# Four-layer styled convolution stack with linear layers and low-rank adapters

A Trainium2 kernel in raw Bass, and a series of changes to it. Each change is traced through the code, then its result is given.

`setup_program` builds style tables, folded weights and adapter factors and begins the first phase. `main_program` then walks 32 phases (four iterations of four layers for two sample groups), convolving phase `n` while the linear layer of phase `m = n - 1` finishes. The tensor engine writes eight PSUM banks, `bank_a` and `bank_b`, which convolutions, transposes, adapter products and linear sums share in turn. The scalar and vector engines evacuate them, Pool scales inputs and weights, and the sync queue moves data. Nothing is scheduled automatically: counted semaphores such as `lin_done`, `x_ready`, `y2_ends` and `raw_ready` order the reuse of banks and buffers between engines.

## The inputs

The reference program's inputs, by name, type and shape:

~~~text
x: float32 [128, 32, 512]
cond_512: float32 [128, 64]
L0_cond_weights: float32 [4, 32, 32, 3]
L0_cond_biases: float32 [4, 32]
L0_cond_mod_w: float32 [4, 32, 64]
L0_cond_mod_b: float32 [4, 32]
L0_ffn_W: float32 [512, 512]
L0_ffn_bias: float32 [512]
L0_ffn_A: float32 [16, 16, 512]
L0_ffn_Bf: float32 [16, 512, 16]
L0_ffn_coeffs: float32 [16]
L0_ffn_scales: float32 [16]
L1_cond_weights: float32 [4, 32, 32, 3]
L1_cond_biases: float32 [4, 32]
L1_cond_mod_w: float32 [4, 32, 64]
L1_cond_mod_b: float32 [4, 32]
L1_ffn_W_base: float32 [512, 512]
L1_ffn_b_base: float32 [512]
L1_ffn_W_router: float32 [8, 512]
L1_ffn_lora_A: float32 [8, 16, 512]
L1_ffn_lora_B: float32 [8, 512, 16]
L2_cond_weights: float32 [4, 32, 32, 3]
L2_cond_biases: float32 [4, 32]
L2_cond_mod_w: float32 [4, 32, 64]
L2_cond_mod_b: float32 [4, 32]
L2_ffn_gate: float32 [8, 16]
L2_ffn_kernel: float32 [512, 512]
L2_ffn_bias: float32 [512]
L2_ffn_lora_A: float32 [16, 32, 512]
L2_ffn_lora_B: float32 [16, 512, 32]
L2_ffn_lora_A_shared: float32 [32, 512]
L2_ffn_lora_B_shared: float32 [512, 32]
L3_cond_weights: float32 [4, 32, 32, 3]
L3_cond_biases: float32 [4, 32]
L3_cond_mod_w: float32 [4, 32, 64]
L3_cond_mod_b: float32 [4, 32]
L3_ffn_W_up: float32 [512, 512]
L3_ffn_gate_w: float32 [4, 512]
L3_ffn_expert_bias: float32 [4]
L3_ffn_lora_A: float32 [4, 8, 512]
L3_ffn_lora_B: float32 [4, 512, 8]
~~~

## The kernel

This version passes the check below. Parts that the changes do not touch are left out, as marked.

~~~python
from contextlib import ExitStack
import numpy as np
import concourse.bass as bass
from concourse import mybir
SAMPLES, CH, LEN = 128, 32, 512
LAYERS, CONVS, TAPS, STYLE = 4, 4, 3, 64
P = 128
ROWS = P // CH
GROUP = ROWS * ROWS
GROUPS = SAMPLES // GROUP
ITERS = GROUPS // 2
KB = LEN // P
HALO = LEN + 2
E1, R1 = 8, 16
R2 = 32
E3, R3 = 4, 8
SCALE = 1.0 / float(np.sqrt(CH * TAPS ** 2))
EPS = 1e-08
Z1 = E1 * R1 + 2 * E1
Z23 = 2 * R2
LORA1_SCALE = 2.0
LOWEST = -3.0e38
F32 = mybir.dt.float32
F32R = mybir.dt.float32r
PASSES = ((0, 0), (0, 1), (1, 0))
ALU = mybir.AluOpType
ACT = mybir.ActivationFunctionType
AX = mybir.AxisListType
T_A, T_A2, T_B, T_B2, T_S = 0, CONVS, CONVS + 1, CONVS + 2, CONVS + 4
T_E = T_S + 1
KINDS = T_E + 4
GF = 2 * ROWS
RAW, TAPS_V, GHOSTS = 2 * TAPS - 1, 2 * TAPS + 2, 2
PAIRS_V = ((3, 0), (1, 1), (5, -1))
PAD = 2
ON_ACT, ON_DVE = (0, 2), (1, 3)
DOWN = (
# ... lines 38 to 40 left out
DOWN_FACTORS = (0.125, 0.375)
# ... lines 42 to 51 left out
def conv0_tiles(pe, banks, keep, l):
    for t in range(TAPS):
        for d in range(ROWS):
            for r in range(ROWS):
                rows, c = slice(CH * r, CH * (r + 1)), (r + d) % ROWS
                last = pe.matmul(banks[r][CH * c:CH * (c + 1)], keep["cw"][rows, 0, l, t],
                                 keep["xs"][rows, (r + c) % ROWS, t:t + LEN],
                                 start=(t == 0), stop=(t == TAPS - 1), skip_group_check=True)
    return last
# ... lines 61 to 84 left out
def setup_program(nc, ctx, io, keep, scratch):
    def sb(name, shape, dt=F32):
        return ctx.enter_context(nc.sbuf_tensor(name, shape, dt))
    def sem(name):
        return ctx.enter_context(nc.semaphore(name))
    LK = LAYERS * CONVS
    GR = GROUPS * ROWS
# ... lines 92 to 99 left out
    SIDES = (0, 1, 3, 2, 2)
# ... lines 101 to 106 left out
    BIASES = LAYERS * 3 * 2 * GR
# ... lines 108 to 112 left out
    DN = LAYERS * TAPS * CH
# ... lines 114 to 170 left out
    def column(kind, r):
        return table[:, 0, 0, kind, r:r + 1]
    with nc.Block() as block:
        @block.sync
        def _(sp):
# ... lines 176 to 178 left out
            ):
                sp.dma_start(dst, src).then_inc(loaded[name], 16)
            for b in range(ROWS):
                sp.dma_start(keep["x_in"][:, b], io["x"][0][:, b]).then_inc(keep["x_loaded"][b], 16)
            for name, dst, src in (("coeffs", coeffs[:], io["coeffs"]), ("scales", scales[:], io["scales"]),
                                   ("b0", b0, io["b0"]), ("a0", a0, io["a0"]),
                                   ("w0", w0[:], io["w"][:, 0])):
                sp.dma_start(dst, src).then_inc(loaded[name], 16)
            sp.wait_ge(square_ready, 1)
            sp.wait_ge(scale_ready, 1)
            for name, dst, src in (("a1", a1, io["a1"][:, :, 0:P]), ("b1", b1, io["b1"])):
                sp.dma_start(dst, src).then_inc(loaded[name], 16)
            sp.wait_ge(keep["c0_done"], 1)
            for name, dst, src in (("w2", w2[:], io["w"][:, 2]), ("b2", b2[:], io["b2"]), ("a2", a2[:], io["a2"])):
                sp.dma_start(dst, src).then_inc(loaded[name], 16)
            sp.wait_ge(keep["xb_ready"], ROWS)
            for b in range(ROWS):
                sp.dma_start(keep["x_in"][:, b], io["x"][1][:, b]).then_inc(keep["x_loaded"][b], 16)
            sp.wait_ge(w2_ready, KB)
            sp.dma_start(scratch["w2"], w2[:]).then_inc(w2_out, 16)
# ... lines 199 to 207 left out
            sp.wait_ge(w2_out, 16)
        @block.scalar
        def _(act):
            a = nc.scalar
            for name, dst, src in (
                ("gate", gate_t[:], io["gate_t"]), ("delta", delta[:], io["delta"]),
                ("as2", as2[:], io["as2"]), ("bs2", bs2[:], io["bs2"]),
                ("r1", r1[:], io["a1"][:, :, P:]), ("a3", a3[:], io["a3"]),
            ):
                act.dma_start(dst, src).then_inc(loaded[name], 16)
            for j in range(len(PASSES)):
                act.dma_start(b3[E3 * R3 * j:E3 * R3 * (j + 1)], io["b3"]).then_inc(loaded["b3"], 16)
            n = 0
            for dst, src in (
                (keep["ident"][:], io["ident"]), (keep["iota"][:], io["iota"]),
                (keep["ob"][:], io["ob"]), (keep["eb3"][:], io["eb3"]), (keep["cb3"][:], io["cb3"]),
            ):
                act.dma_start(dst, src).then_inc(kept, 16)
                n += 1
            act.wait_ge(loaded["cw"], 16)
            for k in range(CONVS):
                a.activation(sq[:, :, k], cw[:, k], ACT.Square).then_inc(squares, 1)
            act.wait_ge(mod_ready, 3)
            a.activation(mod_sq[:, :, 0:2], mod[:, :, 0:2, 1], ACT.Square)
            a.activation(mod_sq[:, :, 2], mod[:, :, 3, 0], ACT.Square)
            a.activation(mod_sq[:, :, 3:5], mod_v[:, :, 0], ACT.Square).then_inc(square_ready, 1)
            act.wait_ge(var_ready, 1)
            a.activation(root[:], var[:], ACT.Sqrt).then_inc(root_ready, 1)
            def products(n):
                act.wait_ge(keep["pr_done"], n + 1)
                if n:
                    act.wait_ge(keep["wv_ready"], n)
                for r in range(ROWS):
                    a.activation(raw_v[:, r, 1:RAW + 1].rearrange("p k o -> p (k o)"), bank_a[r][:, 0:RAW * CH],
                                 ACT.Copy).then_inc(keep["raw_ready"], 1)
                    a.activation(wv[:, r, TAPS_V:].rearrange("p k o -> p (k o)"),
                                 bank_a[r][:, RAW * CH:(RAW + GHOSTS) * CH], ACT.Copy).then_inc(keep["ghosts_ready"], 1)
            def evacuate_2(u):
                scale, bank = (T_A + 2, T_A2)[u], (bank_b, bank_a)[u]
                act.wait_ge(keep["c2_done"], u + 1)
                for r in ON_ACT:
                    a.activation(y2[u][:, r, 1:LEN + 1], bank[r][:], ACT.Identity, bias=column(T_B2 + u, r),
                                 scale=column(scale, r)).then_inc(keep["y2_act"], 1)
            products(0)
            for p in range(KB):
# ... lines 253 to 258 left out
                act.wait_ge(w0_done, p + 1)
                a.activation(w0_add[:, p], bank_a[p][:], ACT.Copy).then_inc(w0_copied, 1)
            act.wait_ge(bias_done, 1)
            for i in range(2):
                a.activation(bias_2[:, 2 * i:2 * i + 2].rearrange("p l k u f -> p (l k u f)"),
                             bank_a[i][:, 0:2 * 3 * 2 * GR], ACT.Copy).then_inc(bias_copied, 1)
            act.wait_ge(table_ready, 1)
            evacuate_2(0)
# ... lines 267 to 277 left out
            for name, raw, hi, *_ in small:
                act.wait_ge(loaded[name], 16 * (len(PASSES) if name == "b3" else 1))
                a.activation(hi, raw, ACT.Copy).then_inc(small_hi, 1)
            for h in range(2):
# ... lines 282 to 285 left out
        def _(pool):
            g = nc.gpsimd
            def scaled_weights(n):
                if n:
                    pool.wait_ge(keep["pr_done"], n)
                g.tensor_tensor(w2s[:], cw[:, 2, 0].rearrange("p t o -> p (t o)").unsqueeze(1)
                                .broadcast_to((P, ROWS, TAPS * CH)),
                                table[:, 0, 0, T_A + 1, ROWS * n:ROWS * (n + 1)].unsqueeze(2)
                                .broadcast_to((P, ROWS, TAPS * CH)), ALU.mult).then_inc(keep["w2s_ready"], 1)
            def scaled_input(n):
                for b in range(ROWS):
                    pool.wait_ge(keep["x_loaded"][b], 16 * (n + 1))
                    g.tensor_tensor(xs[:, b, 1:LEN + 1], keep["x_in"][:, b],
                                    column(T_S, ROWS * n + b).broadcast_to((P, LEN)),
                                    ALU.mult).then_inc(keep["xs_ready"], 1)
            def blurred(n):
                pool.wait_ge(keep["raw_ready"], ROWS * (n + 1))
                for i, (src, dst, at) in enumerate(((raw_v, sum_v[0], 1), (sum_v[0], sum_v[1], 1), (sum_v[1], wv, 0))):
                    if i:
                        pool.wait_ge(keep["v_sums"], 2 * n + i)
                    count = RAW + 1 + i
                    ins = g.tensor_tensor(dst[:, :, at:at + count].rearrange("p r k o -> p r (k o)"),
                                          src[:, :, 0:count].rearrange("p r k o -> p r (k o)"),
                                          src[:, :, 1:count + 1].rearrange("p r k o -> p r (k o)"), ALU.add)
                    ins.then_inc(keep["v_sums"] if i < 2 else keep["wv_ready"], 1)
            pool.wait_ge(loaded["cw"], 16)
            pool.wait_ge(scale_ready, 1)
            scaled_weights(0)
            pool.wait_ge(pads_zero, 1)
            scaled_input(0)
            pool.wait_ge(loaded["coeffs"], 16)
            pool.wait_ge(loaded["scales"], 16)
            pool.wait_ge(loaded["b0"], 16)
            g.tensor_tensor(mix[:], coeffs[:], scales[:], ALU.mult).then_inc(mix_done, 1)
            pool.wait_ge(mix_done, 1)
# ... lines 321 to 323 left out
            blurred(0)
            pool.wait_ge(loaded["gate"], 16)
            pool.wait_ge(loaded["delta"], 16)
            for kk in range(4):
# ... lines 328 to 341 left out
        def _(dve):
            v = nc.vector
            steps = 0
            def then(ins):
                nonlocal steps
                steps += 1
                ins.then_inc(chain, 1)
                dve.wait_ge(chain, steps)
            def wide(small_, n):
                return small_.unsqueeze(2).broadcast_to((P, small_.shape[1], n))
# ... lines 352 to 370 left out
            def m(k, side):
                return mod[:, :, k, side].rearrange("p l (i c) -> p i l c", i=ITERS)
            def m_v(k, u):
                return mod_v[:, :, k, u].rearrange("p l (i c) -> p i l c", i=ITERS)
            def d(side):
                return demod[:, :, side].rearrange("p l (i c) -> p i l c", i=ITERS)
            def bias(k):
                return conv_b[:, :, k].unsqueeze(1).unsqueeze(3).broadcast_to((P, ITERS, LAYERS, GF))
            S_SIDE = 0
# ... lines 380 to 495 left out
        def _(pe):
# ... lines 497 to 503 left out
            for l in range(LAYERS):
                for k in range(2):
                    for g in range(ROWS):
                        last = pe.matmul(mod_v_ps[CH * g:CH * (g + 1), l, k].rearrange("p u f -> p (u f)"),
                                         mod_w[:, CONVS * l + 2 + k], cond_v[:, g].rearrange("s u f -> s (u f)"),
                                         start=True, stop=True)
            last.then_inc(mod_done, 1)
            pe.wait_ge(sum_ready, 1)
            pe.wait_ge(square_ready, 1)
            for l in range(LAYERS):
                for i, k in enumerate(SIDES):
                    out = var_last_ps[:, l] if i == 4 else var_ps[:, l, i]
                    for r in range(ROWS):
                        rows = slice(CH * r, CH * (r + 1))
                        last = pe.matmul(out[rows], sq[rows, l, k, 0], mod_sq[rows, l, i], start=True, stop=True)
            last.then_inc(var_done, 1)
            pe.wait_ge(up_ready, 1)
            pe.wait_ge(keep["w2s_ready"], 1)
            pe.wait_ge(mod_ready, 3)
            product_tiles(pe, bank_a, keep, 0).then_inc(keep["pr_done"], 1)
            pe.wait_ge(keep["xs_ready"], ROWS)
            pe.wait_ge(pads_zero, 1)
            pe.wait_ge(var_ready, 1)
            conv0_tiles(pe, bank_b, keep, 0).then_inc(keep["c0_done"], 1)
            pe.wait_ge(b0_ready, 2)
            pe.wait_ge(loaded["a0"], 16)
            pe.wait_ge(keep["raw_ready"], ROWS)
            pe.wait_ge(keep["ghosts_ready"], ROWS)
            for p in range(KB):
                for kk in range(2):
                    last = pe.matmul(bank_a[p][:], a0[:, kk, p * P:(p + 1) * P], b0[:, kk], start=(kk == 0), stop=(kk == 1))
                last.then_inc(w0_done, 1)
            pe.wait_ge(bias_w_ready, 1)
            pe.wait_ge(bias_v_ready, 1)
            pe.wait_ge(w0_copied, 2)
            for l in range(LAYERS):
                for kind in range(3):
                    at = (l % 2 * 3 + kind) * 2 * GR
                    for r in range(ROWS):
                        rows = slice(CH * r, CH * (r + 1))
                        last = pe.matmul(bank_a[l // 2][rows, at:at + 2 * GR], bias_w[rows, l, r % 2, kind],
                                         bias_v[rows, l].rearrange("p u f -> p (u f)"), start=True, stop=True)
            last.then_inc(bias_done, 1)
            pe.wait_ge(keep["y0_act"], 2)
            pe.wait_ge(keep["y0_dve"], 2)
# ... lines 549 to 551 left out
            pe.wait_ge(bias_copied, 2)
            conv2_tiles(pe, bank_a, keep, 1).then_inc(keep["c2_done"], 1)
            pe.wait_ge(loaded["as2"], 16)
            pe.wait_ge(loaded["bs2"], 16)
            pe.wait_ge(keep["y2_ends"], 1)
            for p in range(KB):
                pe.matmul(w2_ps[p][:], as2[:, p * P:(p + 1) * P], bs2[:], start=True, stop=True).then_inc(w2_done, 1)
            pe.wait_ge(keep["w2s_ready"], 2)
            pe.wait_ge(keep["y2_ends"], 2)
            product_tiles(pe, bank_a, keep, 0).then_inc(keep["pr_done"], 1)
            pe.wait_ge(gm_ready, 4)
            pe.wait_ge(loaded["a2"], 16)
            pe.wait_ge(loaded["b2"], 16)
            g2 = gmat[:].rearrange("p k b r -> p k (b r)")
            for banks, raw, done, added in ((b2_ps, b2, b2_done, 2), (a2_ps, a2, a2_done, KB)):
                pe.wait_ge(w2_ready, added)
                for h in range(2):
                    for kk in range(4):
                        last = pe.matmul(banks[h][:], g2[:, kk, h * P:(h + 1) * P], raw[:, kk],
                                         start=(kk == 0), stop=(kk == 3))
                    last.then_inc(done, 1)
            pe.wait_ge(down_ready, 1)
            pe.wait_ge(keep["raw_ready"], 2 * ROWS)
            pe.wait_ge(keep["ghosts_ready"], 2 * ROWS)
            for u in range(2):
                down_tiles(pe, bank_a, keep, 0, u).then_inc(keep["dn_done"], 1)
def main_program(nc, ctx, io, keep, scratch):
    def sb(name, shape, dt=F32):
        return ctx.enter_context(nc.sbuf_tensor(name, shape, dt))
    def sem(name):
        return ctx.enter_context(nc.semaphore(name))
# ... lines 583 to 585 left out
    y2, y3 = keep["y2"], keep["y3"]
    y3t = [sb(f"y3t_{part}", [P, KB, GROUP * CH], F32R) for part in ("hi", "lo")]
    z_raw = sb("z_raw", [P, GROUP * CH])
    logits = sb("logits", [P, GROUP * CH])
    z_sum = sb("z_sum", [P, ROWS, Z23])
    z = sb("z", [P, ROWS, P])
    zt = [sb(f"zt_{part}", [P, GROUP * CH], F32R) for part in ("hi", "lo")]
    lg, r_a, r_b, oh, oh2, ex = (sb(n, [P, ROWS, E1]) for n in ("lg", "r_a", "r_b", "oh", "oh2", "ex"))
    m1, m2, ix, den = (sb(n, [P, ROWS]) for n in ("m1", "m2", "ix", "den"))
    w_raw, w_sum = keep["w_raw"], keep["w_sum"]
    w = [[sb(f"w{u}_{part}", [P, KB, LEN], F32R) for part in ("hi", "lo")] for u in range(2)]
    out_tiles = [sb(f"out_tile{u}", [P, LEN]) for u in range(2)]
    ident = keep["ident"]
    bank_a, bank_b = keep["bank_a"], keep["bank_b"]
    z_ps, logit_ps = bank_b[0], bank_b[1]
    zt_ps = bank_a[3]
    lin_ps = [bank_b[2], bank_b[3], bank_b[0], bank_b[1]]
    x_loaded = keep["x_loaded"]
    adapters_loaded = sem("adapters_loaded")
    w_raw_loaded, w_hi, w_lo, w_kept = (sem(n) for n in ("w_raw_loaded", "w_hi", "w_lo", "w_kept"))
    eff_done, w_sum_ready = sem("eff_done"), sem("w_sum_ready")
    w_loaded = [sem(f"w_loaded{u}") for u in range(2)]
    stored = [sem(f"stored{u}") for u in range(2)]
    xs_ready, xb_ready, c2_done, dn_done = (keep[n] for n in ("xs_ready", "xb_ready", "c2_done", "dn_done"))
    tr_done, half_done = sem("tr_done"), sem("half_done")
    c0_done, pr_done, w2s_ready, v_sums, wv_ready, raw_ready, ghosts_ready, y0_act, y0_dve = (
        keep[n] for n in ("c0_done", "pr_done", "w2s_ready", "v_sums", "wv_ready", "raw_ready", "ghosts_ready",
                          "y0_act", "y0_dve"))
    y2_act, y2_dve, y2_ends = (keep[n] for n in ("y2_act", "y2_dve", "y2_ends"))
    y3_act, y3_dve = sem("y3_act"), sem("y3_dve")
    y3t_hi, y3t_ready = sem("y3t_hi"), sem("y3t_ready")
    lin_done, x_ready = sem("lin_done"), sem("x_ready")
    z_done, z_raw_ready, z_turned, exp_in, exp_done, z_ready, zt_done, zt_hi, zt_ready, rchain = (
        sem(n) for n in ("z_done", "z_raw_ready", "z_turned", "exp_in", "exp_done", "z_ready", "zt_done", "zt_hi",
                         "zt_ready", "rchain"))
    STEP = 2 * LAYERS
    PHASES = ITERS * STEP
    EFF = (1, 4)
    def layer(n):
        return n % STEP // 2
    def group(n):
        return 2 * (n // STEP) + n % 2
    def tiles(n, t):
        return ROWS * n + t
    def evacuated(n, t=2):
        return 2 * n + t
    USES = 5
    def use(n):
        return USES * (n // STEP) + (0, 1, 2 + n % 2, 4)[layer(n)]
    MADE = [u for u in range(USES * ITERS) if u < USES or u % USES in (2, 3)]
    MADE_IN = {(0, 1, STEP - 5, STEP - 3, STEP - 2)[u % USES] + STEP * (u // USES): u for u in MADE}
    def made(u, t):
        return KB * MADE.index(u) + t
    def loads(u):
        return sum(1 for v in range(USES, u + 1) if v % 2 == u % 2 and v not in MADE)
    def before(n, layers):
        return sum(1 for i in range(n) if layer(i) in layers)
    def biased(n, t):
        return ROWS * before(n, (0, 1, 2)) + t
    def column(n, kind, r):
        at = ROWS * (n % 2) + r
        return keep["tab"][:, n // STEP, layer(n), kind, at:at + 1]
    def columns(n, kind):
        at = ROWS * (n % 2)
        return keep["tab"][:, n // STEP, layer(n), kind, at:at + ROWS]
    with nc.Block() as block:
        @block.sync
        def _(sp):
            def load_x(G):
                for b in range(ROWS):
                    sp.dma_start(x_in[:, b], io["x"][G][:, b]).then_inc(x_loaded[b], 16)
            def load_adapters(it):
                for g in range(2):
                    for j, (i_a, i_b) in enumerate(PASSES):
                        rows = slice(R2 * j, R2 * (j + 1))
                        sp.dma_start(keep["a2s"][rows, g].bitcast(F32),
                                     scratch["a2"][i_a][2 * it + g]).then_inc(adapters_loaded, 16)
                        sp.dma_start(keep["b2s"][rows, g].bitcast(F32),
                                     scratch["b2"][i_b][2 * it + g]).then_inc(adapters_loaded, 16)
            def load_raw(l):
                src = scratch["w2"] if l == 2 else io["w"][:, l]
                sp.dma_start(w_raw[:], src).then_inc(w_raw_loaded, 16)
            def keep_weights(u, l):
                sp.wait_ge(w_lo, made(u, KB))
                for i in range(2):
                    sp.dma_start(scratch["w"][i, l], w[u % 2][i][:].bitcast(F32)).then_inc(w_kept, 16)
            def load_weights(u, l):
                for i in range(2):
                    sp.dma_start(w[u % 2][i][:].bitcast(F32), scratch["w"][i, l]).then_inc(w_loaded[u % 2], 16)
# ... lines 675 to 679 left out
            for n in range(1, PHASES + 1):
# ... lines 681 to 700 left out
                if n % STEP == STEP - 1 and it + 1 < ITERS:
                    sp.wait_ge(lin_done, tiles(n - 1, 0))
                    sp.wait_ge(w_kept, 32 * 3)
                    load_weights(USES * (it + 1), 0)
# ... lines 705 to 720 left out
            def scaled_weights(n):
                pool.wait_ge(pr_done, n)
                g_.tensor_tensor(w2s[:], keep["cw"][:, 2, layer(n)].rearrange("p t o -> p (t o)").unsqueeze(1)
                                 .broadcast_to((P, ROWS, TAPS * CH)),
                                 columns(n, T_A + 1).unsqueeze(2).broadcast_to((P, ROWS, TAPS * CH)),
                                 ALU.mult).then_inc(w2s_ready, 1)
# ... lines 727 to 764 left out
        def _(act):
            a = nc.scalar
            def evacuate_0(n):
                act.wait_ge(c0_done, n + 1)
                for r in ON_ACT:
                    a.activation(y0[:, r, PAD:PAD + LEN], bank_b[r][:], ACT.Identity, bias=column(n, T_B, r), scale=column(n, T_A, r)).then_inc(y0_act, 1)
            def evacuate_2(n, u):
                scale, bank = (T_A + 2, T_A2)[u], (bank_b, bank_a)[u]
                act.wait_ge(c2_done, 2 * n + u + 1)
                for r in ON_ACT:
                    a.activation(y2[u][:, r, 1:LEN + 1], bank[r][:], ACT.Identity, bias=column(n, T_B2 + u, r), scale=column(n, scale, r)).then_inc(y2_act, 1)
            def evacuate_3(n):
                for u in range(2):
                    act.wait_ge(dn_done, 2 * n + u + 1)
                    r = ON_ACT[u]
                    a.activation(y3[:, r], bank_a[r][:], ACT.Identity, bias=keep["cb3"][:, layer(n):layer(n) + 1], scale=column(n, T_A + 3, r)).then_inc(y3_act, 1)
            def products(n):
                act.wait_ge(pr_done, n + 1)
                act.wait_ge(wv_ready, n)
                for r in range(ROWS):
                    a.activation(raw_v[:, r, 1:RAW + 1].rearrange("p k o -> p (k o)"), bank_a[r][:, 0:RAW * CH],
                                 ACT.Copy).then_inc(raw_ready, 1)
                    a.activation(wv[:, r, TAPS_V:].rearrange("p k o -> p (k o)"),
                                 bank_a[r][:, RAW * CH:(RAW + GHOSTS) * CH], ACT.Copy).then_inc(ghosts_ready, 1)
            def turned(m):
                for k in range(KB):
                    act.wait_ge(tr_done, tiles(m, k + 1))
                    a.activation(y3t[0][:, k], bank_a[k][:], ACT.Copy).then_inc(y3t_hi, 1)
            def adapter(m):
                l = layer(m)
                if l in (1, 3):
                    act.wait_ge(z_done, before(m, (1, 3)) + 1)
                if l == 1:
                    a.activation(z_raw[:], z_ps[:], ACT.Copy)
                    a.activation(logits[0:2 * E1], logit_ps[0:2 * E1], ACT.Copy).then_inc(z_raw_ready, 1)
                elif l == 3:
                    a.activation(z_raw[:], z_ps[:], ACT.Copy).then_inc(z_raw_ready, 1)
            def exponentials(m):
                if layer(m) == 1:
                    act.wait_ge(exp_in, before(m, (1,)) + 1)
                    a.activation(ex[:], r_a[:], ACT.Exp).then_inc(exp_done, 1)
            def adapter_turned(m):
                if layer(m) in (1, 3):
                    rows = E1 * R1 if layer(m) == 1 else len(PASSES) * E3 * R3
                    act.wait_ge(zt_done, before(m, (1, 3)) + 1)
                    a.activation(zt[0][0:rows], zt_ps[0:rows], ACT.Copy).then_inc(zt_hi, 1)
            def weights_hi(u):
                raw = w_raw
                if u % USES in (2, 3):
                    raw = w_sum
                    act.wait_ge(w_sum_ready, KB * (2 * (u // USES) + u % USES - 1))
                    act.wait_ge(lin_done, tiles(STEP * (u // USES) + 2 * (u % USES - 1), 0))
                    if u < USES:
                        act.wait_ge(w_kept, 32 * (u - 1))
                else:
                    if u:
                        act.wait_ge(w_raw_loaded, 16 * (u - (u == 4)))
                    if u == 4:
                        act.wait_ge(lin_done, tiles(STEP - 3, 0))
                for k in range(KB):
                    a.activation(w[u % 2][0][:, k], raw[:, k], ACT.Copy).then_inc(w_hi, 1)
# ... lines 826 to 845 left out
        def _(dve):
            v = nc.vector
            steps = 0
            def then(ins):
                nonlocal steps
                steps += 1
                ins.then_inc(rchain, 1)
                dve.wait_ge(rchain, steps)
            def evacuate_0(n):
                dve.wait_ge(c0_done, n + 1)
                for r in ON_DVE:
                    v.tensor_scalar(y0[:, r, PAD:PAD + LEN], bank_b[r][:], column(n, T_A, r), column(n, T_B, r),
                                    ALU.mult, ALU.add).then_inc(y0_dve, 1)
            def evacuate_2(n, u):
                scale, bank = (T_A + 2, T_A2)[u], (bank_b, bank_a)[u]
                dve.wait_ge(c2_done, 2 * n + u + 1)
                for r in ON_DVE:
                    v.tensor_scalar(y2[u][:, r, 1:LEN + 1], bank[r][:], column(n, scale, r), column(n, T_B2 + u, r),
                                    ALU.mult, ALU.add).then_inc(y2_dve, 1)
                dve.wait_ge(y2_dve, tiles(n, 2 * u + 2))
                dve.wait_ge(y2_act, tiles(n, 2 * u + 2))
                ends = y2[u][:, :, 1:LEN + 1:LEN - 1]
                at = ROWS * (n % 2)
                v.tensor_tensor(ends, ends, keep["tab"][:, n // STEP, layer(n), T_E + 2 * u:T_E + 2 * u + 2, at:at + ROWS]
                                .rearrange("p e r -> p r e"), ALU.add).then_inc(y2_ends, 1)
            def evacuate_3(n):
                for u in range(2):
                    dve.wait_ge(dn_done, 2 * n + u + 1)
                    r = ON_DVE[u]
                    v.tensor_scalar(y3[:, r], bank_a[r][:], column(n, T_A + 3, r), keep["cb3"][:, layer(n):layer(n) + 1],
                                    ALU.mult, ALU.add).then_inc(y3_dve, 1)
            def turned(m):
                for k in range(KB):
                    dve.wait_ge(y3t_hi, tiles(m, k + 1))
                    v.tensor_tensor(y3t[1][:, k], bank_a[k][:], y3t[0][:, k].bitcast(F32),
                                    ALU.subtract).then_inc(y3t_ready, 1)
            def residual(m, b):
                l, g = layer(m), m % 2
                dve.wait_ge(lin_done, tiles(m, b + 1 if l in (1, 3) else b // 2 * 2 + 2))
                if l < LAYERS - 1:
                    dve.wait_ge(xb_ready, biased(m, b + 1))
                    result = x[g][:, b]
                else:
                    result = out_tiles[b % 2][:]
                    if group(m) or b >= 2:
                        dve.wait_ge(stored[b % 2], 16 * (2 * group(m) + b // 2))
                v.tensor_tensor(result, lin_ps[b][:], x[g][:, b], ALU.add).then_inc(x_ready, 1)
            def wide(small, e):
                return small[:].unsqueeze(2).broadcast_to((P, ROWS, e))
            def best(scores, e, mask, top):
                iota = keep["iota"][:, 0:e].unsqueeze(1).broadcast_to((P, ROWS, e))
                then(v.tensor_reduce(top[:], scores, AX.X, ALU.max))
                then(v.tensor_tensor(r_b[:, :, 0:e], scores, wide(top, e), ALU.is_equal))
                then(v.tensor_tensor(r_b[:, :, 0:e], r_b[:, :, 0:e], iota, ALU.mult))
                then(v.tensor_reduce(ix[:], r_b[:, :, 0:e], AX.X, ALU.min))
                then(v.tensor_tensor(mask[:, :, 0:e], wide(ix, e), iota, ALU.is_equal))
            def gated(m):
# ... lines 903 to 938 left out
                ins.then_inc(z_ready, 1)
            def effective(m, half):
                if m % STEP not in EFF:
                    return
                e = 2 * (m // STEP) + EFF.index(m % STEP)
                dve.wait_ge(w_raw_loaded, 16 * (2 if m < STEP else 4))
                if e:
                    u = USES * ((e - 1) // 2) + 2 + (e - 1) % 2
                    dve.wait_ge(w_lo, made(u, KB))
                for k in (2 * half, 2 * half + 1):
                    dve.wait_ge(eff_done, KB * e + k + 1)
                    v.tensor_tensor(w_sum[:, k], bank_b[k][:], w_raw[:, k], ALU.add).then_inc(w_sum_ready, 1)
            def adapter_turned(m):
                l = layer(m)
                if l in (1, 3):
                    rows = slice(0, E1 * R1) if l == 1 else slice(2 * E3 * R3, 3 * E3 * R3)
                    dve.wait_ge(zt_hi, before(m, (1, 3)) + 1)
                    v.tensor_tensor(zt[1 if l == 1 else 0][rows], zt_ps[rows], zt[0][rows].bitcast(F32),
                                    ALU.subtract).then_inc(zt_ready, 1)
# ... lines 958 to 983 left out
        def _(pe):
            def conv0(n):
                if n >= 2:
                    pe.wait_ge(x_ready, tiles(n - 2, ROWS))
                    if (n - 2) % STEP in EFF:
                        pe.wait_ge(w_sum_ready, summed(n - 2) + KB)
                pe.wait_ge(xs_ready, tiles(n, ROWS))
                conv0_tiles(pe, bank_b, keep, layer(n)).then_inc(c0_done, 1)
            def products(n):
                pe.wait_ge(w2s_ready, n + 1)
                pe.wait_ge(y2_ends, 2 * n)
                product_tiles(pe, bank_a, keep, layer(n)).then_inc(pr_done, 1)
            def conv2(n, u):
                if u == 0:
                    pe.wait_ge(y0_act, evacuated(n))
                    pe.wait_ge(y0_dve, evacuated(n))
                    pe.wait_ge(wv_ready, n + 1)
                    pe.wait_ge(ghosts_ready, tiles(n, ROWS))
                elif n:
                    pe.wait_ge(y3t_ready, tiles(n - 1, KB))
                conv2_tiles(pe, (bank_b, bank_a)[u], keep, u).then_inc(c2_done, 1)
            def down(n, u):
                pe.wait_ge(y2_ends, 2 * n + 2)
                if n + 1 < PHASES:
                    pe.wait_ge(raw_ready, tiles(n + 1, ROWS))
                    pe.wait_ge(ghosts_ready, tiles(n + 1, ROWS))
                down_tiles(pe, bank_a, keep, layer(n), u).then_inc(dn_done, 1)
            def turn(m):
                pe.wait_ge(y3_act, evacuated(m))
                pe.wait_ge(y3_dve, evacuated(m))
                for k in range(KB):
                    for b in range(ROWS):
                        ins = pe.transpose(bank_a[k][:, P * b:P * (b + 1)], y3[:, b, P * k:P * (k + 1)], ident[:])
                    ins.then_inc(tr_done, 1)
            def adapter(m, convolve):
                l = layer(m)
                if l not in (1, 3):
                    return
                pe.wait_ge(y3t_ready, tiles(m, KB))
                if convolve:
                    pe.wait_ge(y2_ends, 2 * (m + 1) + 1)
                else:
                    pe.wait_ge(x_ready, tiles(m - 1, ROWS))
                if l == 1:
                    for k in range(KB):
                        for i, (ai, yi) in enumerate(PASSES):
                            pe.matmul(z_ps[:], keep["a1"][ai][:, k], y3t[yi][:, k],
                                      start=(k == 0 and i == 0), stop=(k == KB - 1 and i == 2))
                ps, columns, weights_ = (logit_ps, 2 * E1, keep["r1"]) if l == 1 else (z_ps, 2 * Z23, keep["a3"])
                for k in range(KB):
                    for yi in range(2):
                        ins = pe.matmul(ps[0:columns], weights_[:, k], y3t[yi][:, k],
                                        start=(k == 0 and yi == 0), stop=(k == KB - 1 and yi == 1))
                ins.then_inc(z_done, 1)
            def effective(m, half):
                if m % STEP not in EFF:
                    return
                g = EFF.index(m % STEP)
                pe.wait_ge(adapters_loaded, 192 * (m // STEP + 1))
                if half:
                    pe.wait_ge(x_ready, tiles(m, 2))
                for k in (2 * half, 2 * half + 1):
                    pe.matmul(bank_b[k][:], keep["a2s"][:, g, P * k:P * (k + 1)], keep["b2s"][:, g],
                              start=True, stop=True).then_inc(eff_done, 1)
            def to_tokens(m):
                l = layer(m)
                if l not in (1, 3):
                    return
                pe.wait_ge(z_raw_ready, before(m, (1, 3)) + 1)
                for t in range(ROWS):
                    tokens = slice(P * t, P * (t + 1))
                    ins = pe.transpose(z_ps[:, tokens], z_raw[:, tokens], ident[:])
                    if l == 1:
                        ins = pe.transpose(logit_ps[:, tokens], logits[:, tokens], ident[:])
                ins.then_inc(z_turned, 1)
            def adapter_turn(m):
                l = layer(m)
                if l not in (1, 3):
                    return
                rows = E1 * R1 if l == 1 else len(PASSES) * E3 * R3
                pe.wait_ge(z_ready, before(m, (1, 3)) + 1)
                if m + 2 < PHASES:
                    pe.wait_ge(raw_ready, tiles(m + 2, ROWS))
                    pe.wait_ge(ghosts_ready, tiles(m + 2, ROWS))
                for t in range(ROWS):
                    ins = pe.transpose(zt_ps[0:rows, P * t:P * (t + 1)], z[:, t, 0:rows], ident[:])
                ins.then_inc(zt_done, 1)
            def base(m, pair, swap):
                HALF = P // 2
                last = swap == 1 and layer(m) in (0, 2)
                if swap:
                    pe.wait_ge(half_done, ROWS * m + 2 * (pair + 1))
                for k in range(KB):
                    for i, (yi, wi) in enumerate(PASSES):
                        for h in range(2):
                            b, rows = 2 * pair + (h + swap) % 2, slice(HALF * h, HALF * (h + 1))
                            ins = pe.matmul(lin_ps[b][:], y3t[yi][rows, k, P * b:P * (b + 1)],
                                            w[use(m) % 2][wi][rows, k], start=(swap == 0 and k == 0 and i == 0),
                                            stop=(last and k == KB - 1 and i == 2), skip_group_check=True)
                            if not swap and k == KB - 1 and i == 2:
                                ins.then_inc(half_done, 1)
                            if last and k == KB - 1 and i == 2:
                                ins.then_inc(lin_done, 1)
            def adapted(m, b):
                l = layer(m)
                if l not in (1, 3):
                    return
                tokens = slice(P * b, P * (b + 1))
                if l == 1:
                    for i, (zi, bi) in enumerate(PASSES):
                        ins = pe.matmul(lin_ps[b][:], zt[zi][:, tokens], keep["b1"][bi][:], start=False, stop=(i == 2),
                                        skip_group_check=True)
                else:
                    ins = pe.matmul(lin_ps[b][:], zt[0][0:len(PASSES) * E3 * R3, tokens], keep["b3s"][:],
                                    start=False, stop=True, skip_group_check=True)
                ins.then_inc(lin_done, 1)
            def weights(m, convolve):
                if convolve:
                    pe.wait_ge(y2_ends, 2 * (m + 1) + 1)
                u = use(m)
                if u in MADE:
                    pe.wait_ge(w_lo, made(u, KB))
                else:
                    pe.wait_ge(w_loaded[u % 2], 32 * loads(u))
            def linear_back(m):
                base(m, 0, 1)
                adapter_turn(m)
                base(m, 1, 0)
                pe.wait_ge(zt_ready, before(m, (1, 3)) + 1)
                for b in range(2):
                    adapted(m, b)
                base(m, 1, 1)
                for b in (2, 3):
                    adapted(m, b)
            def summed(m):
                return KB * (2 * (m // STEP) + EFF.index(m % STEP))
            for n in range(1, PHASES + 1):
                m, convolve = n - 1, n < PHASES
                adapts = layer(m) in (1, 3)
                if convolve:
                    conv0(n)
                turn(m)
                if convolve:
                    conv2(n, 0)
                    conv2(n, 1)
                if adapts:
                    adapter(m, convolve)
                pe.wait_ge(y3t_ready, tiles(m, KB))
                weights(m, convolve)
                base(m, 0, 0)
                effective(m, 0)
                if adapts:
                    to_tokens(m)
                elif m % STEP not in EFF:
                    base(m, 1, 0)
                if n + 1 < PHASES:
                    products(n + 1)
                if adapts:
                    linear_back(m)
                else:
                    base(m, 0, 1)
                    if m % STEP in EFF:
                        pe.wait_ge(w_sum_ready, summed(m) + 2)
                        base(m, 1, 0)
                    base(m, 1, 1)
                    effective(m, 1)
                if convolve:
                    down(n, 0)
                    down(n, 1)
def build(nc, io):
    with ExitStack() as ctx:
        def sb(name, shape, dt=F32):
            return ctx.enter_context(nc.sbuf_tensor(name, shape, dt))
        def pair(name, shape):
            return [sb(f"{name}_{part}", shape, F32R) for part in ("hi", "lo")]
        def ksem(name):
            return ctx.enter_context(nc.semaphore(name))
        keep = {
            **{n: ksem(n) for n in ("xs_ready", "c0_done", "pr_done", "w2s_ready", "v_sums", "wv_ready", "raw_ready",
                                    "ghosts_ready", "y0_act", "y0_dve", "c2_done", "dn_done", "xb_ready",
                                    "y2_act", "y2_dve", "y2_ends")},
            "a2_out": [ksem(f"a2_out{i}") for i in range(4)],
            "bank_a": [ctx.enter_context(nc.psum_tensor(f"bank_a{r}", [P, LEN], F32)) for r in range(ROWS)],
            "bank_b": [ctx.enter_context(nc.psum_tensor(f"bank_b{r}", [P, LEN], F32)) for r in range(ROWS)],
# ... lines 1168 to 1179 left out
            "x_loaded": [ctx.enter_context(nc.semaphore(f"x_loaded{b}")) for b in range(ROWS)],
# ... lines 1181 to 1197 left out
        scratch = {
            "w": nc.dram_tensor("w_scratch", [2, LAYERS, P, KB, LEN], F32).ap(),
            "w2": nc.dram_tensor("w2_scratch", [P, KB, LEN], F32).ap(),
            "a2": nc.dram_tensor("a2_scratch", [2, 8, R2, LEN], F32).ap(),
            "b2": nc.dram_tensor("b2_scratch", [2, 8, R2, LEN], F32).ap(),
# ... lines 1203 to 1207 left out
def host_layout(i):
    c = np.ascontiguousarray
    def rows(a):
        return c(a.reshape((KB, P) + a.shape[1:]).swapaxes(0, 1))
    def rep(a):
        return c(np.tile(a, (ROWS,) + (1,) * (a.ndim - 1)))
    def every(a):
        return c(np.tile(a[None], (P,) + (1,) * a.ndim))
# ... lines 1216 to 1235 left out
    return {k: c(a) for k, a in {
# ... lines 1237 to 1249 left out
        "iota": np.tile(np.arange(8, dtype=np.float32) - 8.0, (P, 1)),
# ... lines 1251 to 1255 left out
        "delta": np.tile(np.eye(R2, dtype=np.float32), (ROWS, 1)),
# ... lines 1257 to 1263 left out
def kernel(**inputs):
# ... lines 1265 to 1268 left out
    io = {k: nc.dram_tensor(f"in_{k}", a.shape, mybir.dt.from_np(a.dtype), kind="ExternalInput").ap()
          for k, a in arrays.items()}
    io["out"] = nc.dram_tensor("out_x", arrays["x"].shape, F32, kind="ExternalOutput").ap()
# ... lines 1272 to 1276 left out
~~~

## The check

Each version is built for the chip and then run in the instruction-level simulator with its race detector on. The run must end, and the outputs must be finite and agree with the reference within bounds. A version can fail by a data race (a PSUM bank conflict among them), a semaphore race, a deadlock, NaN or inf, wrong values, a read of memory that it has not written, or a refusal by the build. The simulator fills memory that was never written with NaN and refuses most reads of bytes that still belong to an earlier tile.

## Change 1, to the kernel above

~~~diff
--- before.py
+++ after.py
@@ -598,7 +598,7 @@
     ident = keep["ident"]
     bank_a, bank_b = keep["bank_a"], keep["bank_b"]
     z_ps, logit_ps = bank_b[0], bank_b[1]
-    zt_ps = bank_a[3]
+    zt_ps = logit_ps
     lin_ps = [bank_b[2], bank_b[3], bank_b[0], bank_b[1]]
     x_loaded = keep["x_loaded"]
     adapters_loaded = sem("adapters_loaded")
@@ -607,7 +607,7 @@
     w_loaded = [sem(f"w_loaded{u}") for u in range(2)]
     stored = [sem(f"stored{u}") for u in range(2)]
     xs_ready, xb_ready, c2_done, dn_done = (keep[n] for n in ("xs_ready", "xb_ready", "c2_done", "dn_done"))
-    tr_done, half_done = sem("tr_done"), sem("half_done")
+    tr_done = sem("tr_done")
     c0_done, pr_done, w2s_ready, v_sums, wv_ready, raw_ready, ghosts_ready, y0_act, y0_dve = (
         keep[n] for n in ("c0_done", "pr_done", "w2s_ready", "v_sums", "wv_ready", "raw_ready", "ghosts_ready",
                           "y0_act", "y0_dve"))
@@ -881,7 +881,7 @@
                                     ALU.subtract).then_inc(y3t_ready, 1)
             def residual(m, b):
                 l, g = layer(m), m % 2
-                dve.wait_ge(lin_done, tiles(m, b + 1 if l in (1, 3) else b // 2 * 2 + 2))
+                dve.wait_ge(lin_done, tiles(m, b + 1))
                 if l < LAYERS - 1:
                     dve.wait_ge(xb_ready, biased(m, b + 1))
                     result = x[g][:, b]
@@ -1068,22 +1068,14 @@
                 for t in range(ROWS):
                     ins = pe.transpose(zt_ps[0:rows, P * t:P * (t + 1)], z[:, t, 0:rows], ident[:])
                 ins.then_inc(zt_done, 1)
-            def base(m, pair, swap):
-                HALF = P // 2
-                last = swap == 1 and layer(m) in (0, 2)
-                if swap:
-                    pe.wait_ge(half_done, ROWS * m + 2 * (pair + 1))
+            def base(m, b):
+                l = layer(m)
                 for k in range(KB):
                     for i, (yi, wi) in enumerate(PASSES):
-                        for h in range(2):
-                            b, rows = 2 * pair + (h + swap) % 2, slice(HALF * h, HALF * (h + 1))
-                            ins = pe.matmul(lin_ps[b][:], y3t[yi][rows, k, P * b:P * (b + 1)],
-                                            w[use(m) % 2][wi][rows, k], start=(swap == 0 and k == 0 and i == 0),
-                                            stop=(last and k == KB - 1 and i == 2), skip_group_check=True)
-                            if not swap and k == KB - 1 and i == 2:
-                                ins.then_inc(half_done, 1)
-                            if last and k == KB - 1 and i == 2:
-                                ins.then_inc(lin_done, 1)
+                        ins = pe.matmul(lin_ps[b][:], y3t[yi][:, k, P * b:P * (b + 1)], w[use(m) % 2][wi][:, k],
+                                        start=(k == 0 and i == 0), stop=(k == KB - 1 and i == 2 and l in (0, 2)))
+                if l in (0, 2):
+                    ins.then_inc(lin_done, 1)
             def adapted(m, b):
                 l = layer(m)
                 if l not in (1, 3):
@@ -1091,11 +1083,10 @@
                 tokens = slice(P * b, P * (b + 1))
                 if l == 1:
                     for i, (zi, bi) in enumerate(PASSES):
-                        ins = pe.matmul(lin_ps[b][:], zt[zi][:, tokens], keep["b1"][bi][:], start=False, stop=(i == 2),
-                                        skip_group_check=True)
+                        ins = pe.matmul(lin_ps[b][:], zt[zi][:, tokens], keep["b1"][bi][:], start=False, stop=(i == 2))
                 else:
                     ins = pe.matmul(lin_ps[b][:], zt[0][0:len(PASSES) * E3 * R3, tokens], keep["b3s"][:],
-                                    start=False, stop=True, skip_group_check=True)
+                                    start=False, stop=True)
                 ins.then_inc(lin_done, 1)
             def weights(m, convolve):
                 if convolve:
@@ -1106,15 +1097,13 @@
                 else:
                     pe.wait_ge(w_loaded[u % 2], 32 * loads(u))
             def linear_back(m):
-                base(m, 0, 1)
                 adapter_turn(m)
-                base(m, 1, 0)
+                base(m, 2)
                 pe.wait_ge(zt_ready, before(m, (1, 3)) + 1)
-                for b in range(2):
+                for b in range(3):
                     adapted(m, b)
-                base(m, 1, 1)
-                for b in (2, 3):
-                    adapted(m, b)
+                base(m, 3)
+                adapted(m, 3)
             def summed(m):
                 return KB * (2 * (m // STEP) + EFF.index(m % STEP))
             for n in range(1, PHASES + 1):
@@ -1130,22 +1119,21 @@
                     adapter(m, convolve)
                 pe.wait_ge(y3t_ready, tiles(m, KB))
                 weights(m, convolve)
-                base(m, 0, 0)
+                base(m, 0)
                 effective(m, 0)
                 if adapts:
                     to_tokens(m)
-                elif m % STEP not in EFF:
-                    base(m, 1, 0)
+                    base(m, 1)
                 if n + 1 < PHASES:
                     products(n + 1)
                 if adapts:
                     linear_back(m)
                 else:
-                    base(m, 0, 1)
+                    base(m, 1)
                     if m % STEP in EFF:
                         pe.wait_ge(w_sum_ready, summed(m) + 2)
-                        base(m, 1, 0)
-                    base(m, 1, 1)
+                    base(m, 2)
+                    base(m, 3)
                     effective(m, 1)
                 if convolve:
                     down(n, 0)
~~~

The change moves `zt_ps` from `bank_a[3]` to `logit_ps`, and replaces the paired half-row `base` passes and `half_done` with one full-row `base` per block, the blocks signalling `lin_done` in order. Two things are to be checked: whether every access to `logit_ps` and `zt_ps` in `bank_b[1]` ends before `base(m, 3)` overwrites it, and whether `lin_done` reaches `tiles(m, b + 1)` only once block `b` is complete.

On an adapter layer the tensor engine issues `base(m, 0)`, `to_tokens`, `base(m, 1)`, `products(n + 1)`, then `linear_back`. `to_tokens` waits for `z_raw_ready`, raised by the scalar engine's last copy out of the adapter sums. `adapter_turn` waits for `z_ready`, raised at the end of `gated`, and only then transposes into `bank_b[1]`. `zt_done` releases the scalar copy into `zt[0]`, `zt_hi` the vector subtract, and `zt_ready` the tensor engine. Between the transposes and that last wait lies only `base(m, 2)`, which writes `bank_b[0]`. Both readers of `zt_ps` have therefore finished before `base(m, 3)` writes `bank_b[1]`.

On layers 0 and 2 the increment sits on the last of the 12 matmuls of `base(m, b)`, and the blocks run 0, 1, 2, 3. On layers 1 and 3 only `adapted` raises `lin_done`: for 0, 1, 2 after `base(m, 2)`, then for 3 after `base(m, 3)`. The Trainium skill, "TensorE: Matmul & The Clock Gate", states that matmuls complete in program order. With four increments per phase, a count of 4m+b+1 means that blocks 0 to b are complete.

Verdict: it passes the check.

Result: the version passed the check.

## Change 2, to the kernel above

~~~diff
--- before.py
+++ after.py
@@ -1131,20 +1131,19 @@
                 pe.wait_ge(y3t_ready, tiles(m, KB))
                 weights(m, convolve)
                 base(m, 0, 0)
-                effective(m, 0)
                 if adapts:
                     to_tokens(m)
-                elif m % STEP not in EFF:
-                    base(m, 1, 0)
+                else:
+                    base(m, 0, 1)
+                    effective(m, 0)
                 if n + 1 < PHASES:
                     products(n + 1)
                 if adapts:
                     linear_back(m)
                 else:
-                    base(m, 0, 1)
                     if m % STEP in EFF:
                         pe.wait_ge(w_sum_ready, summed(m) + 2)
-                        base(m, 1, 0)
+                    base(m, 1, 0)
                     base(m, 1, 1)
                     effective(m, 1)
                 if convolve:
~~~

The change reorders the non-adapter layers so that `base(m, 0, 1)` runs before `effective(m, 0)`, and `base(m, 1, 0)` always follows `products(n + 1)`. Two things are to be checked: whether `bank_b[0]` and `bank_b[1]` are read into `w_sum` before `base(m, 1, 0)` overwrites them, and whether the waits on `half_done`, `eff_done` and `lin_done` can all be met in the new order.

`base(m, 1, 0)` writes `lin_ps[2]` and `lin_ps[3]`, which are `bank_b[0]` and `bank_b[1]`. In phases of `EFF`, `effective(m, 0)` fills those banks for k = 0 and 1; the vector engine waits for each `eff_done`, adds the bank into `w_sum` and raises `w_sum_ready`. `summed(m)` counts four per earlier use, so `summed(m) + 2` is reached after exactly these two reads, and that wait still stands before `base(m, 1, 0)`. In other phases the banks last held `conv2(n, 0)`, and `weights` has already waited for `y2_ends` of 2n+1.

`base(m, 0, 0)` adds two to `half_done`, and `base(m, 0, 1)` waits for 4m+2. `base(m, 1, 0)` adds two more, and `base(m, 1, 1)` waits for 4m+4. Both waits follow their own raisers on one queue, so the later `eff_done` and `pr_done` are held by nothing outside that queue that is new. `lin_done` reaches 4m+2 earlier and 4m+4 still after `base(m, 1, 1)`. The early `residual` reads touch `bank_b[2]` and `bank_b[3]`, which `effective(m, 1)` rewrites only after `x_ready` of 4m+2.

Verdict: it passes the check.

Result: the version passed the check.

## Change 3, to the kernel above

~~~diff
--- before.py
+++ after.py
@@ -881,7 +881,7 @@
                                     ALU.subtract).then_inc(y3t_ready, 1)
             def residual(m, b):
                 l, g = layer(m), m % 2
-                dve.wait_ge(lin_done, tiles(m, b + 1 if l in (1, 3) else b // 2 * 2 + 2))
+                dve.wait_ge(lin_done, tiles(m, b + 1))
                 if l < LAYERS - 1:
                     dve.wait_ge(xb_ready, biased(m, b + 1))
                     result = x[g][:, b]
@@ -1091,11 +1091,10 @@
                 tokens = slice(P * b, P * (b + 1))
                 if l == 1:
                     for i, (zi, bi) in enumerate(PASSES):
-                        ins = pe.matmul(lin_ps[b][:], zt[zi][:, tokens], keep["b1"][bi][:], start=False, stop=(i == 2),
-                                        skip_group_check=True)
+                        ins = pe.matmul(lin_ps[b][:], zt[zi][:, tokens], keep["b1"][bi][:], start=False, stop=(i == 2))
                 else:
                     ins = pe.matmul(lin_ps[b][:], zt[0][0:len(PASSES) * E3 * R3, tokens], keep["b3s"][:],
-                                    start=False, stop=True, skip_group_check=True)
+                                    start=False, stop=True)
                 ins.then_inc(lin_done, 1)
             def weights(m, convolve):
                 if convolve:
~~~

The change makes `residual` wait for `tiles(m, b + 1)` of `lin_done` on every layer, and drops `skip_group_check=True` from the matmuls in `adapted`. Two things are to be checked: whether the increment of `lin_done` that brings it to `tiles(m, b + 1)` follows the last matmul into `lin_ps[b]`, and whether the build and simulator accept `adapted` continuing groups that `base` opened with `skip_group_check=True`.

On layers 0 and 2 the increments of `lin_done` come from the second pass, `base(m, pair, 1)`. Its block index is `2 * pair + (h + swap) % 2`, so with `swap` of 1 the loop over `h` takes the odd block first. At k = 3 and i = 2, h = 0 finishes block 1 and raises `lin_done` to 4m+1. Only then does h = 1 issue the last matmul of block 0, on rows 64 to 127, and raise 4m+2.

In phase 0, `residual(0, 0)` now waits for a count of 1, which block 1's matmul supplies. The vector engine may read `lin_ps[0]`, which is `bank_b[2]`, while block 0's last matmul writes it; the `xb_ready` wait orders nothing against the tensor engine. The Trainium skill, "PSUM — Partial Sum Buffer", calls this overlap a collision that corrupts the read.

`adapted` returns at once unless `l in (1, 3)`, so its matmuls begin in phase 2. Their `start` and `stop` values are unchanged. The conflict in phase 0 comes first.

Verdict: it fails with a data race.

Result: the version failed with a data race.

~~~text
PsumBankConflict: PSUM bank conflict (core 0): DVE READ(bank_b2) and the earlier PE WRITE(bank_b2) both use PSUM bank 6, partitions 0-31, and nothing orders them: the earlier instruction is PE instruction #948 and engine DVE is only synchronized with PE instructions through #947. Two engines may not access one 2048-byte PSUM bank within the same 32-partition quadrant at the same time, reads included and whether or not their bytes overlap (here partitions 0-127 on PE and 0-127 on DVE): the bank is one single-ported RAM per partition and the hardware does not arbitrate. On trn2 the NEFF runs to completion and NRT reports TRAINIUM_NC_ERROR_TYPE_PSUM_COLLISION (NRT_EXEC_COMPLETED_WITH_ERR, code 1004), a colliding read can return corrupted data and a colliding Activation or DVE write is mostly dropped; measured for every pairing of a PE write, an Activation read or write and a DVE read or write in one block, clean across quadrants and across banks. Order the two with a semaphore wait, or put them on different banks. (neuron-cc's scheduler fences such pairs, in a pass concourse does not run; Tile serializes the accesses to each PSUM bank.)
[cut]
~~~
